# A change to a kernel

A Trainium2 kernel in raw Bass. Each change is traced through the code before it is run; then its result is given, and at the end why.

## The inputs

From the reference program:

~~~python
kernel_name = 'mk_seq_postln_d2_jaxref_r8_18b9cc'
~~~

The reference program's inputs, by name, type and shape:

~~~text
L0_attn_x: float32 [4, 1024, 128]
L0_attn_Mq: float32 [128, 512]
L0_attn_Mk: float32 [128, 512]
L0_attn_Mv: float32 [128, 128]
L0_ffn_q_w: float32 [128, 128]
L0_ffn_q_b: float32 [128]
L0_ffn_k_w: float32 [128, 64]
L0_ffn_k_b: float32 [64]
L0_ffn_v_w: float32 [128, 64]
L0_ffn_v_b: float32 [64]
L0_ffn_o_w: float32 [128, 128]
L0_ffn_o_b: float32 [128]
L0_ffn_router_w: float32 [128, 8]
L0_ffn_router_b: float32 [8]
L0_ffn_w1: float32 [8, 128, 256]
L0_ffn_b1: float32 [8, 256]
L0_ffn_w2: float32 [8, 256, 128]
L0_ffn_b2: float32 [8, 128]
L1_attn_W1: float32 [128, 128]
L1_attn_conv_w: float32 [128, 1, 3]
L1_attn_conv_b: float32 [128]
L1_attn_A: float32 [256]
L1_attn_Wb: float32 [256, 128]
L1_attn_bb: float32 [256]
L1_attn_Wc: float32 [128, 256]
L1_attn_bc: float32 [128]
L1_attn_Wd: float32 [128, 128]
L1_attn_bd: float32 [128]
L1_attn_Wdelta: float32 [256, 128]
L1_attn_bdelta: float32 [256]
L1_attn_W2: float32 [128, 128]
L1_attn_Wlast: float32 [128, 128]
L1_ffn_gate_w: float32 [8, 128]
L1_ffn_gate_b: float32 [8]
L1_ffn_w1: float32 [8, 512, 128]
L1_ffn_b1: float32 [8, 512]
L1_ffn_w2: float32 [8, 128, 512]
L1_ffn_b2: float32 [8, 128]
~~~

## The kernel

This version passes the check below. Parts that the changes do not touch are left out, as marked.

~~~python
from contextlib import ExitStack
import concourse.bass as bass
import numpy as np
from concourse import mybir
F32 = mybir.dt.float32
F32R = mybir.dt.float32r
ACT = mybir.ActivationFunctionType
ALU = mybir.AluOpType
AX = mybir.AxisListType.X
ds = bass.ds
D = 128
B, S = 4, 1024
N = B * S
TILE = 128
TILES = N // TILE
PAD = TILE
TAIL = S
BANK = 512
G = 8
EPS = 1e-5
E = 8
class Core:
    def __init__(self, nc, stack):
        self.nc, self.stack, self.sems = nc, stack, []
    def sb(self, name, shape, dt=F32, stack=None):
        return (stack or self.stack).enter_context(self.nc.sbuf_tensor(name, shape, dt))
    def ps(self, name, shape, stack):
        return stack.enter_context(self.nc.psum_tensor(name, shape, F32))
    def sem(self, name):
        self.sems.append(self.nc.alloc_semaphore(name=name))
        return self.sems[-1]
# ... lines 32 to 37 left out
    sem = core.sem(f"{name}_loaded")
    with nc.Block() as block:
        @block.sync
        def _(sp):
            for dst, src in loads:
                sp.dma_start(dst, src).then_inc(sem, 16)
            sp.wait_ge(sem, 16 * len(loads))
def layer_norm_stage(core, name, src, dst, mean_w, loads=()):
    nc = core.nc
    CH = N // BANK
    CREDIT = 2
# ... lines 49 to 63 left out
        turn = core.sem(f"{name}_turn")
# ... lines 65 to 75 left out
            def _(sp):
                for to, at in loads:
                    sp.dma_start(to, at).then_inc(loaded, 16)
                if loads:
                    sp.wait_ge(loaded, 16 * len(loads))
# ... lines 81 to 137 left out
def values_stage(core, name, xT, w_v, values, width, dve_work):
    nc = core.nc
    PER = BANK // D
    with ExitStack() as st:
        acc = core.ps(f"{name}_acc", [D, 2, PER, D], st)
        done = core.sem(f"{name}_projected")
        copied = core.sem(f"{name}_copied")
        with nc.Block() as block:
            @block.tensor
            def _(pe):
                for c in range(TILES // PER):
                    if c >= 2:
                        pe.wait_ge(copied, c - 1)
                    for t in range(PER):
                        tile = c * PER + t
                        last = nc.tensor.matmul(acc[:, c % 2, t, 0:width], xT[:, PAD + tile * TILE:PAD + (tile + 1) * TILE],
                                                w_v, start=True, stop=True)
                    last.then_inc(done, 1)
            block.vector(dve_work)
            @block.scalar
            def _(act):
                for c in range(TILES // PER):
                    act.wait_ge(done, c + 1)
                    nc.scalar.activation(values[:, c * PER:(c + 1) * PER, :],
                                         acc[:, c % 2, :, 0:width],
                                         ACT.Copy).then_inc(copied, 1)
# ... lines 164 to 180 left out
        copied = core.sem("a_copied")
# ... lines 182 to 188 left out
        y_done = core.sem("a_y_done")
        loaded = core.sem("a_loaded")
        CREDIT = G
# ... lines 192 to 198 left out
            def _(sp):
                for to, at in loads:
                    sp.dma_start(to, at).then_inc(loaded, 16)
                sp.wait_ge(loaded, 16 * len(loads))
# ... lines 203 to 318 left out
KPH = 4
GROUPS = 4
MAX_ROWS = 16
UNITS = S // TILE
BLOCKS_OF = 2 * GROUPS
BLOCKS_ALL = B * BLOCKS_OF
PAIRS = 16
# ... lines 326 to 351 left out
    for part in range(PARTS_OF):
        for kind in kinds:
# ... lines 354 to 361 left out
    CH = N // BANK
# ... lines 363 to 371 left out
        acc = core.ps("ln0_values", [D, 2, BANK], st)
# ... lines 373 to 391 left out
            def _(sp):
                sp.wait_ge(tiles.split_done, 2)
                for g in range(GROUPS):
                    spread_group(sp, tiles, 0, g, (0,), tiles.spread[g])
# ... lines 396 to 514 left out
def second_attention_order(number):
    items, pair, at = [], 0, 0
    n = number % BLOCKS_OF
    first = n % GROUPS == 0
    last = first and number > 0
    for u in range(UNITS):
        half = 0
        for kind in "EMEEMEW" if first and u == 2 else "EMEwEMEw":
# ... lines 523 to 537 left out
        if last and u in (1, 3, 6):
            items.append(("S F  O"[u - 1], None, None))
        if n in (1, 2) and u == 0 and number < BLOCKS_ALL - BLOCKS_OF:
            items.append(("P", n - 1, None))
# ... lines 542 to 548 stand in the diff
    w_group, w_out, values, split_done, spread = tiles.w_group, tiles.w_out, tiles.values, tiles.split_done, tiles.spread
    with ExitStack() as st:
        ring = core.ps("m_ring", [D, 3, BANK], st)
        acc = core.ps("m_acc", [D, BANK], st)
        pairs = core.ps("m_pairs", [D, 2, 2, BANK], st)
# ... lines 554 to 557 left out
        identr = core.sb("m_ident", [D, D], F32R, st)
# ... lines 559 to 564 left out
        ready = core.sem("m_ready")
# ... lines 566 to 568 left out
        ring_taken = core.sem("m_ring_taken")
        pair_full = core.sem("m_pair_full")
        pair_taken = core.sem("m_pair_taken")
# ... lines 572 to 577 left out
        sums_done = core.sem("m_sums_done")
        log_done = core.sem("m_log_done")
# ... lines 580 to 585 stand in the diff
        START = []
        UNIT_AT = {}
        for number, items in enumerate(ORDER):
            START.append(len(KINDS))
            for kind, which, u in items:
# ... lines 591 to 597 stand in the diff
        BY_VECTOR = [sum(kind == "C" for kind in KINDS[:at + 1]) for at in range(len(KINDS))]
        def by_scalar(at):
            return at + 1 - BY_VECTOR[at]
        with nc.Block() as block:
            @block.tensor
            def _(pe):
                def bank(at):
                    if at >= 3:
                        if KINDS[at - 3] == "C":
                            pe.wait_ge(q_ready, BY_VECTOR[at - 3])
                        else:
                            pe.wait_ge(ring_taken, by_scalar(at - 3))
# ... lines 610 to 640 left out
                def weigh(number, u, half):
# ... lines 642 to 660 left out
                def finish(f, o):
                    pe.wait_ge(sums_done, f + 1)
                    nc.tensor.matmul(o, pick, sums[:, f % 2, :], start=True, stop=True).then_inc(ring_full, 1)
# ... lines 664 to 669 stand in the diff
                        pe.wait_ge(ready, 1)
                        columns(0, ring[:, 0, :])
                for number in range(BLOCKS_ALL):
                    at = START[number]
                    for kind, which, u in ORDER[number]:
                        if kind == "M":
# ... lines 676 to 681 stand in the diff
                            o = bank(at)
                            at += 1
                            if kind == "E":
# ... lines 685 to 693 left out
                for u in (UNITS - 2, UNITS - 1):
                    for half in range(2):
# ... lines 696 to 701 stand in the diff
                    if head == HEADS[0] and UNITS * number + u >= SLOTS:
                        act.wait_ge(weighed, UNITS * number + u - SLOTS + 1)
                    nc.scalar.activation(probs[:, u % SLOTS, head, :], ring[:, bank, :], ACT.Exp,
                                         scale=0.5).then_inc(ring_taken, 1)
                def plain_copy(batch, half, bank):
                    act.wait_ge(split_done, 2 * batch - 2 + half + 1)
                    nc.scalar.activation(plain[:, half, :], ring[:, bank, :], ACT.Identity,
                                         bias=w_group[:, D:D + 1]).then_inc(ring_taken, 1)
                def take_sums(f):
                    act.wait_ge(weighed, UNITS * GROUPS * (f + 1))
                    nc.scalar.activation(sums[:, f % 2, :], acc[:, :], ACT.Copy).then_inc(sums_done, 1)
# ... lines 713 to 757 left out
            def _(dve):
# ... lines 759 to 785 left out
                for number in range(BLOCKS_ALL):
                    at = START[number]
                    for kind, which, u in ORDER[number]:
                        if kind == "M":
# ... lines 790 to 792 left out
                            if which == PAIRS - LEAD and number + 1 < BLOCKS_ALL:
                                row_maxima(number + 1)
# ... lines 795 to 800 stand in the diff
                    sp.dma_start(k[1][:, g, :].bitcast(F32), tiles.k_init[:, :].bitcast(F32)).then_inc(odd_set, 16)
                    sp.dma_start(q[1][:, g, :].bitcast(F32), xT[:, PAD + N:PAD + N + S]).then_inc(odd_set, 16)
                sp.wait_ge(odd_set, 16 * 2 * GROUPS)
                for batch in range(1, B):
                    sp.wait_ge(split_done, 2 * batch + 2)
                    for g in range(GROUPS):
                        spread_group(sp, tiles, batch, g, (0, 1), spread[g])
                for g in range(GROUPS):
                    sp.wait_ge(spread[g], SPREADS * (2 * B - 1))
            @block.gpsimd
            def _(pool):
# ... lines 812 to 839 left out
                for number in range(BLOCKS_ALL):
# ... lines 841 to 843 left out
                    if n == 0 and batch:
                        pool.wait_ge(weighed, UNITS * number)
                        stage_values(GROUPS - 1, batch)
                    if n > GROUPS and batch + 1 < B:
                        pool.wait_ge(weighed, UNITS * number)
                        stage_values(n - 1 - GROUPS, batch + 1)
                    if n % GROUPS == 0 and number:
                        normalize(number // GROUPS - 1)
# ... lines 852 to 881 stand in the diff
            return a.unsqueeze(1).broadcast_to(big)
        with nc.Block() as block:
            @block.sync
# ... lines 885 to 917 stand in the diff
                pool.wait_ge(lo_done, len(to_split))
            @block.vector
            def _(dve):
                done = [0]
                def then(instruction):
                    done[0] += 1
                    instruction.then_inc(step, 1)
                    dve.wait_ge(step, done[0])
                def reduce(out, a, op):
                    then(nc.vector.tensor_reduce(out[:, :], a[:, :, :], AX, op))
                def tt(out, a, b, op):
                    then(nc.vector.tensor_tensor(out[:, :, :], a, b, op))
                def pick_first(out, a, m, order):
                    tt(cand, a[:, :, :], wide(m), ALU.is_equal)
# ... lines 932 to 941 stand in the diff
                dve.wait_ge(exped, 1)
# ... lines 943 to 952 left out
                tt(gate, p[:, :, :], first[:, :, :], ALU.mult)
                then(nc.vector.tensor_tensor(m1[:, :], m1[:, :], m2[:, :], ALU.add))
# ... lines 955 to 1115 stand in the diff
def convolution_stage(core, x, w, vecs, xa):
    nc = core.nc
    with ExitStack() as st:
        ps = core.ps("c_ps", [D, 2, 2, BANK], st)
        x1 = core.sb("c_x1", [D, 2, S + 2], F32, st)
        left = core.sb("c_left", [D, 2, S], F32, st)
        both = core.sb("c_both", [D, 2, S], F32, st)
# ... lines 1123 to 1132 left out
            def _(pe):
                for b in range(B):
                    if b >= 2:
                        pe.wait_ge(x1_done, b - 1)
                    for h in range(2):
                        last = nc.tensor.matmul(ps[:, b % 2, h, :], w[:, W1_AT, :],
                                                x[:, b * S + h * BANK:b * S + (h + 1) * BANK], start=True, stop=True)
                    last.then_inc(projected, 1)
# ... lines 1141 to 1179 left out
    CH = N // BANK
# ... lines 1181 to 1183 left out
        def tmp(label):
            return core.sb(f"d_{label}", [D, 4, BANK], F32, st)
# ... lines 1186 to 1311 left out
            def _(pool):
                with pool.Fori(0, CH - 1, 2) as c:
                    for q in range(4):
                        pool.wait_ge(inverse_done, 2 * c + q + 5)
                        pool.wait_ge(poly_done, 2 * P * (c + 2) - 3 + q)
                        pool.wait_ge(z2_done, 2 * c + q + 1)
                        nc.gpsimd.tensor_tensor(z[:, q, :], u[:, q, :], inverse[:, q, :], ALU.mult).then_inc(z_done, 1)
# ... lines 1319 to 1329 left out
        bias = core.sb("o_bias", [D, 1], F32, st)
# ... lines 1331 to 1339 left out
        y_done = core.sem("o_y_done")
        turn = core.sem("o_turn")
        CREDIT = 2
# ... lines 1343 to 1378 left out
            def _(act):
                act.preload_act_table_set("silu_and_others")
                act.sem_inc(res_done, CREDIT)
                with act.Fori(0, B) as b:
                    for h in range(2):
                        act.wait_ge(res_ready, 2 * b + h + 1)
                        act.wait_ge(z_done, 2 * b + h + 1)
                        nc.scalar.activation(res[:, h, :], res_ps[:, h, :], ACT.Silu).then_inc(res_done, 1)
# ... lines 1387 to 1404 left out
                def finish(b):
                    for h in range(2):
                        dve.wait_ge(last_ready, 2 * b + h + 1)
                        dve.wait_ge(x_out_done, 2 * b + h + 1)
                        nc.vector.tensor_tensor(y[:, half_of(b, h)], x_out[:, h, :], last_ps[:, h, :],
                                                ALU.add).then_inc(y_done, 1)
# ... lines 1411 to 1436 left out
SORT_TILES = (N + E * (TILE - 1)) // TILE + 1
SORT_TILES += -SORT_TILES % 4
TABLE = SORT_TILES + 2
PER = BANK // D
U32 = mybir.dt.uint32
I32 = mybir.dt.int32
NEXT = 2
def sort_stage(core, src, turning, router_bias, iota, mean_w, before, resets, starts, zeros, scratch, x_tok, slots,
               tile_expert):
    nc = core.nc
    RING, THREE, WIDTH = 4, 3, D + E
    GROUPS = [range(t, min(t + THREE, TILES)) for t in range(0, TILES, THREE)]
    with ExitStack() as st:
        turned = core.ps("q_turned", [TILE, RING, BANK], st)
        earlier = core.ps("q_earlier", [TILE, 2, TILES, E], st)
        big = [TILE, TILES, E]
        def tmp(label, shape=big, dt=F32):
            return core.sb(f"q_{label}", shape, dt, st)
        x, p, left, cand = tmp("x"), tmp("p"), tmp("left"), tmp("cand")
        first, second, gate, chosen = tmp("first"), tmp("second"), tmp("gate"), tmp("chosen")
        m0, total, inv, m1, m2, r, weight, place = (tmp(n, [TILE, TILES]) for n in (
            "m0", "total", "inv", "m1", "m2", "r", "weight", "place"))
# ... lines 1459 to 1462 left out
        rows = tmp("rows", [TILE, TILES, D])
# ... lines 1464 to 1469 left out
        turned_done = core.sem("q_turned_done")
        copied = core.sem("q_copied")
# ... lines 1472 to 1479 left out
        def row(a):
            return a.unsqueeze(1).broadcast_to(big)
        with nc.Block() as block:
            @block.sync
            def _(sp):
                for c in range(SORT_TILES // 8):
                    sp.dma_start(scratch[c * 8 * TILE:(c + 1) * 8 * TILE, :].rearrange("(t p) d -> p t d", p=TILE),
                                 zeros.rearrange("p (t d) -> p t d", d=D)).then_inc(cleared, 16)
                sp.wait_ge(cleared, 16 * (SORT_TILES // 8))
# ... lines 1489 to 1505 left out
            def _(act):
                for c, tiles in enumerate(GROUPS):
                    act.wait_ge(turned_done, c + 1)
                    nc.scalar.activation(x_tok[:, tiles[0]:tiles[-1] + 1, :],
                                         groups(c, len(tiles))[:, :, 0:D], ACT.Copy).then_inc(copied, 1)
                act.wait_ge(to_exp, 1)
                nc.scalar.activation(p[:, :, :], x[:, :, :], ACT.Exp).then_inc(exped, 1)
# ... lines 1513 to 1515 left out
                def then(instruction):
                    done[0] += 1
                    instruction.then_inc(step, 1)
                    dve.wait_ge(step, done[0])
                def reduce(out, a, op):
                    then(nc.vector.tensor_reduce(out[:, :], a[:, :, :], AX, op))
                def tt(out, a, b, op):
                    then(nc.vector.tensor_tensor(out[:, :, :], a, b, op))
# ... lines 1524 to 1596 left out
def sorted_experts_stage(core, scratch, results, tile_expert, w1, w2, b2, b2_mask, select,
                         ident):
    nc = core.nc
    HIDDEN = w2.shape[2]
    REC = HIDDEN * D + HIDDEN
    LOADS = SORT_TILES // PER
    CREDIT = 2
# ... lines 1604 to 1612 left out
        selectr = core.sb("f_selectr", [D, D], F32R, st)
        turned = core.ps("f_turned", [D, 2, PER, TILE], st)
# ... lines 1615 to 1618 left out
        ready = core.sem("f_ready")
        turned_done = core.sem("f_turned_done")
        xs_done = core.sem("f_xs_done")
        weights_done = core.sem("f_weights_done")
        up_done = core.sem("f_up_done")
        low_done = core.sem("f_low_done")
        high_done = core.sem("f_high_done")
        down_done = core.sem("f_down_done")
        out_done = core.sem("f_out_done")
        stored = core.sem("f_stored")
# ... lines 1629 to 1731 left out
def gather_norm_stage(core, results, slots, x_tok, out):
    nc = core.nc
    CH = TILES // PER
    with ExitStack() as st:
# ... lines 1736 to 1751 left out
        stored = core.sem("g_stored")
# ... lines 1753 to 1756 left out
        with nc.Block() as block:
            @block.gpsimd
            def _(pool):
                for t in range(TILES):
                    nc.gpsimd.indirect_dma_start(fetched[:, t, :], None, results,
                                                 bass.IndirectOffsetOnAxis(ap=slots[:, t:t + 1], axis=0)
                                                 ).then_inc(fetched_in[t // PER], 16)
                for c in range(CH):
                    pool.wait_ge(fetched_in[c], 16 * PER)
# ... lines 1766 to 1782 left out
                def then(instruction):
                    done[0] += 1
                    instruction.then_inc(step, 1)
                    dve.wait_ge(step, done[0])
# ... lines 1787 to 1805 left out
            def _(sp):
                for c in range(CH):
                    sp.wait_ge(normed_done, c + 1)
                    sp.dma_start(out[c * PER * TILE:(c + 1) * PER * TILE, :].rearrange("(t p) d -> p t d", p=TILE),
                                 normed[:, four(c), :]).then_inc(stored, 16)
                sp.wait_ge(stored, 16 * CH)
def build(nc, a, out, scratch, results):
    with ExitStack() as stack:
        core = Core(nc, stack)
        xT = core.sb("xT", [D, PAD + N + TAIL])
        y = core.sb("y", [D, S + N + BANK])
        consts = core.sb("consts_sb", [D, a["consts"].shape[1]])
        bias_out = core.sb("bias_out", [D, 1])
# ... lines 1819 to 1824 stand in the diff
            with ExitStack() as st2:
                w_q = core.sb("w_q", [D, G // 2, TILE], F32, st2)
# ... lines 1827 to 1837 left out
                for g in range(GROUPS):
                    ahead.append((tiles.k[0][:, g, :].bitcast(F32), tiles.k_init[:, :].bitcast(F32)))
                    ahead.append((tiles.q[0][:, g, :].bitcast(F32), xT[:, PAD + N:PAD + N + S]))
# ... lines 1841 to 1867 stand in the diff
            xa = core.sb("s_xa", [D, N], F32, st)
            layer_norm_stage(core, "ln1", tokens_x, tokens_y, mean_w, [(w[:, :, :], a["s_w"]), (vecs[:, :], a["s_vecs"])])
# ... lines 1870 to 1875 left out
        with ExitStack() as st:
            w1 = core.sb("e1_w1", [D, E, 4 * D + 4], F32, st)
            w2 = core.sb("e1_w2", [D, E, 4, D], F32, st)
            b2 = core.sb("e1_b2", [D, E, D], F32, st)
            select = core.sb("e1_select", [D, D], F32, st)
# ... lines 1881 to 1895 left out
    ready = core.sem("prepared")
# ... lines 1897 to 1906 left out
    row = np.arange(D)
# ... lines 1908 to 1914 left out
def layouts(inp):
# ... lines 1916 to 1921 left out
        return np.ascontiguousarray(np.concatenate([w, w], axis=2))
# ... lines 1923 to 1931 left out
    v_init = np.zeros((1, GROUPS, UNITS, HG, 32), np.float32)
# ... lines 1933 to 1943 stand in the diff
    e1 = experts(f["L1_ffn_w1"].transpose(0, 2, 1), f["L1_ffn_b1"], f["L1_ffn_w2"].transpose(0, 2, 1),
                 f["L1_ffn_b2"], 4)
    select = np.zeros((D, E, D), np.float32)
    for e in range(E):
        select[[e, E + e], e, :] = 1.0
    iota = np.broadcast_to(np.concatenate([np.arange(1, E + 1), np.arange(E, 0, -1)]), (D, 2 * E))
    e1_b2 = np.zeros((D, E, D), np.float32)
    e1_b2[0], e1_b2[E] = f["L1_ffn_b2"], f["L1_ffn_b2"]
    row = np.arange(D)
# ... lines 1953 to 1995 left out
    results = nc.dram_tensor("sorted_results", (SORT_TILES * TILE, D), F32).ap()
# ... lines 1997 to 1999 left out
~~~

## The check

Each version is built for the chip and then run in the instruction-level simulator with its race detector on. The run must end, and the outputs must be finite and agree with the reference within bounds. A version can fail by a data race, a semaphore race, a deadlock, NaN or inf, wrong values, a read of memory that it has not written, or a refusal by the build. The simulator fills memory that was never written with NaN and refuses most reads of bytes that still belong to an earlier tile.

## Change 1, to the kernel above

~~~diff
--- before.py
+++ after.py
@@ -542,7 +542,7 @@
         if u == 6 and number + 1 < BLOCKS_ALL:
             items.append(("C", None, None))
     return items
-def second_attention_stage(core, xT, tiles, pick, ident, bias_out, mla):
+def second_attention_stage(core, xT, tiles, pick, ident, bias_out, mla, router, logits):
     nc = core.nc
     SLOTS = 4
     k, q, v_aug, plain, high, low = tiles.k, tiles.q, tiles.v_aug, tiles.plain, tiles.high, tiles.low
@@ -580,6 +580,8 @@
         inverse_done = core.sem("m_inverse_done")
         ao_done = core.sem("m_ao_done")
         turn = core.sem("m_turn")
+        routed = core.sem("m_routed")
+        logits_done = core.sem("m_logits_done")
         ORDER = [second_attention_order(number) for number in range(BLOCKS_ALL)]
         IN_RING = "EPCFO"
         KINDS = ["C"]
@@ -591,7 +593,7 @@
                 if kind in IN_RING:
                     if kind == "E":
                         UNIT_AT[number, u] = len(KINDS)
-                    elif kind in "PF":
+                    elif kind in "PFO":
                         UNIT_AT[number, kind] = len(KINDS)
                     KINDS.append(kind)
         KINDS += ["F", "O"]
@@ -664,6 +666,15 @@
                 def put_out(f, o):
                     pe.wait_ge(ao_done, f + 1)
                     nc.tensor.matmul(o, w_out[:, :], ao[:, :], start=True, stop=True).then_inc(ring_full, 1)
+                def route(f):
+                    stored = UNIT_AT[GROUPS * (f + 1), "O"] if f + 1 < BLOCKS_ALL // GROUPS else len(KINDS) - 1
+                    pe.wait_ge(ring_taken, by_scalar(stored))
+                    if f == 0:
+                        pe.wait_ge(pair_taken, PAIRS * BLOCKS_ALL)
+                    for t in range(4 * f, 4 * f + 4):
+                        last = nc.tensor.matmul(pairs[:, 0, 0, t * E:(t + 1) * E], mla[:, S + t * TILE:S + (t + 1) * TILE],
+                                                router[:, 0:E], start=True, stop=True)
+                    last.then_inc(routed, 1)
                 for pair in range(PAIRS + LEAD):
                     largest(pair)
                     if pair == PAIRS + 3:
@@ -676,6 +687,8 @@
                             pair = PAIRS * (number + 1) + LEAD + which
                             if pair < PAIRS * BLOCKS_ALL:
                                 largest(pair)
+                            elif number == BLOCKS_ALL - 1 and which % 2 == 1 and which // 2 < BLOCKS_ALL // GROUPS - 1:
+                                route(which // 2)
                         elif kind == "W":
                             weigh(number, which, u)
                         elif kind in IN_RING:
@@ -696,6 +709,7 @@
                         weigh(BLOCKS_ALL - 1, u, half)
                 finish(BLOCKS_ALL // GROUPS - 1, bank(len(KINDS) - 2))
                 put_out(BLOCKS_ALL // GROUPS - 1, bank(len(KINDS) - 1))
+                route(BLOCKS_ALL // GROUPS - 1)
             @block.scalar
             def _(act):
                 def exponential(number, head, u, bank):
@@ -795,6 +809,13 @@
                         elif kind == "C":
                             add_columns(number + 1, at % 3, at + 1)
                         at += kind in IN_RING
+                for first, last in ((0, TILES - 4), (TILES - 4, TILES)):
+                    dve.wait_ge(routed, last // 4)
+                    nc.vector.tensor_tensor(logits[:, first:last, :],
+                                            pairs[:, 0, 0, first * E:last * E].rearrange("p (t e) -> p t e", e=E),
+                                            router[:, E:2 * E].unsqueeze(1).broadcast_to([TILE, last - first, E]),
+                                            ALU.add).then_inc(logits_done, 1)
+                dve.wait_ge(logits_done, 2)
             @block.sync
             def _(sp):
                 for g in range(GROUPS):
@@ -852,30 +873,25 @@
                     if number + 1 < BLOCKS_ALL:
                         largest(number + 1)
                 normalize(BLOCKS_ALL // GROUPS - 1)
-def routing_stage(core, name, src, w_router, router_bias, iota, ident, gate_rows, loads,
-                  to_split):
+def routing_stage(core, name, x, iota, ident, rows, gate_dram, written, loads, to_split, x_in, x_parts, x_ready):
     nc = core.nc
     with ExitStack() as st:
-        logits = core.ps(f"{name}_logits", [TILE, TILES, E], st)
-        turned = core.ps(f"{name}_turned", [D, 2, BANK], st)
+        whole = core.ps(f"{name}_whole", [D, 2, BANK], st)
         big = [TILE, TILES, E]
         def tmp(label, shape=big, dt=F32):
             return core.sb(f"{name}_{label}", shape, dt, st)
-        identr = tmp("identr", [D, D], F32R)
-        x, p, left, cand = tmp("x"), tmp("p"), tmp("left"), tmp("cand")
+        p, left, cand = tmp("p"), tmp("left"), tmp("cand")
         first, second, gate = tmp("first"), tmp("second"), tmp("gate")
         m0, total, inv, m1, m2, r = (tmp(n, [TILE, TILES]) for n in ("m0", "total", "inv", "m1", "m2", "r"))
-        parts = tmp("parts", [TILE, TILES, 2 * E], F32R)
-        routed = core.sem(f"{name}_routed")
         step = core.sem(f"{name}_step")
         to_exp = core.sem(f"{name}_to_exp")
         exped = core.sem(f"{name}_exped")
-        parts_done = core.sem(f"{name}_parts_done")
-        turned_done = core.sem(f"{name}_turned_done")
-        copied = core.sem(f"{name}_copied")
         loaded = core.sem(f"{name}_loaded")
         hi_done = core.sem(f"{name}_hi_done")
         lo_done = core.sem(f"{name}_lo_done")
+        gate_done = core.sem(f"{name}_gate_done")
+        whole_done = core.sem(f"{name}_whole_done")
+        whole_copied = core.sem(f"{name}_whole_copied")
         def wide(a):
             return a[:, :].unsqueeze(2).broadcast_to(big)
         def row(a):
@@ -885,33 +901,39 @@
             def _(sp):
                 for to, at in loads:
                     sp.dma_start(to, at).then_inc(loaded, 16)
+                for c in range(TILES // 4):
+                    sp.wait_ge(whole_copied, c + 1)
+                    sp.dma_start(gate_dram[:, c * BANK:(c + 1) * BANK],
+                                 rows[:, c * BANK:(c + 1) * BANK]).then_inc(written[c], 16)
                 sp.wait_ge(loaded, 16 * len(loads))
             @block.tensor
             def _(pe):
-                for t in range(TILES):
-                    last = nc.tensor.matmul(logits[:, t, :], src[:, t * TILE:(t + 1) * TILE], w_router,
-                                            start=True, stop=True)
-                last.then_inc(routed, 1)
-                pe.wait_ge(parts_done, 1)
+                pe.wait_ge(gate_done, 1)
                 for c in range(TILES // 4):
                     if c >= 2:
-                        pe.wait_ge(copied, c - 1)
+                        pe.wait_ge(whole_copied, c - 1)
                     for t in range(4):
-                        last = nc.tensor.matmul(turned[0:2 * E, c % 2, t * TILE:(t + 1) * TILE],
-                                                parts[:, 4 * c + t, :], identr[:, :], start=True, stop=True)
-                    last.then_inc(turned_done, 1)
+                        last = nc.tensor.matmul(whole[0:E, c % 2, t * TILE:(t + 1) * TILE],
+                                                gate[:, 4 * c + t, :], ident, start=True, stop=True)
+                    last.then_inc(whole_done, 1)
             @block.scalar
             def _(act):
                 act.wait_ge(to_exp, 1)
                 nc.scalar.activation(p[:, :, :], x[:, :, :], ACT.Exp).then_inc(exped, 1)
+                act.preload_act_table_set("gelu_and_others")
+                nc.scalar.activation(x_parts[:, 0, 0, :], x_in[:, 0:BANK], ACT.Copy).then_inc(x_ready, 1)
                 for c in range(TILES // 4):
-                    act.wait_ge(turned_done, c + 1)
-                    nc.scalar.activation(gate_rows[0:2 * E, c * BANK:(c + 1) * BANK], turned[0:2 * E, c % 2, :],
-                                         ACT.Copy).then_inc(copied, 1)
+                    act.wait_ge(whole_done, c + 1)
+                    nc.scalar.activation(rows[:, c * BANK:(c + 1) * BANK], whole[0:E, c % 2, :],
+                                         ACT.Copy).then_inc(whole_copied, 1)
             @block.gpsimd
             def _(pool):
                 pool.wait_ge(loaded, 16 * len(loads))
                 for n, (weights, hi, lo) in enumerate(to_split):
+                    if n == 1:
+                        pool.wait_ge(x_ready, 1)
+                        nc.gpsimd.tensor_tensor(x_parts[:, 1, 0, :], x_in[:, 0:BANK], x_parts[:, 0, 0, :].bitcast(F32),
+                                                ALU.subtract).then_inc(x_ready, 1)
                     nc.gpsimd.tensor_copy(hi, weights).then_inc(hi_done, 1)
                     pool.wait_ge(hi_done, n + 1)
                     nc.gpsimd.tensor_tensor(lo, weights, hi.bitcast(F32), ALU.subtract).then_inc(lo_done, 1)
@@ -932,10 +954,6 @@
                     tt(cand, cand[:, :, :], row(order), ALU.mult)
                     reduce(r, cand, ALU.max)
                     tt(out, cand[:, :, :], wide(r), ALU.is_equal)
-                then(nc.vector.tensor_copy(identr[:, :], ident))
-                then(nc.vector.memset(gate_rows[:, :].bitcast(F32), 0.0))
-                dve.wait_ge(routed, 1)
-                tt(x, logits[:, :, :], row(router_bias), ALU.add)
                 reduce(m0, x, ALU.max)
                 then(nc.vector.tensor_tensor(x[:, :, :], x[:, :, :], wide(m0), ALU.subtract))
                 dve.sem_inc(to_exp, 1)
@@ -955,161 +973,147 @@
                 then(nc.vector.tensor_scalar(m1[:, :], m1[:, :], 1e-8, None, ALU.add))
                 then(nc.vector.reciprocal(inv[:, :], m1[:, :]))
                 tt(gate, gate[:, :, :], wide(inv), ALU.mult)
-                then(nc.vector.tensor_copy(parts[:, :, 0:E], gate[:, :, :]))
-                nc.vector.tensor_tensor(parts[:, :, E:2 * E], gate[:, :, :], parts[:, :, 0:E].bitcast(F32),
-                                        ALU.subtract).then_inc(parts_done, 1)
-def experts_stage(core, x_in, w1, b1, w2, b2, select, gate_rows, blocks, residual, scale, y):
+                dve.sem_inc(gate_done, 1)
+def experts_stage(core, x_in, w1, b1, w2, b2, gates, rows, gate_dram, written, x_parts, x_ready, blocks, residual, scale, y):
     nc = core.nc
     U = E * blocks
-    R = 4
     CH = N // BANK
-    CREDIT = U
-    FINISH = 4
-    LAG = 3
+    UNITS = CH * U
+    R = 6
+    HI_LATE = 2
+    LAG = 5
     PARTS = ((0, 0), (0, 1), (1, 0))
     with ExitStack() as st:
         up = core.ps("e_up", [D, R, BANK], st)
-        gate = core.ps("e_gate", [D, 2, BANK], st)
         acc = core.ps("e_acc", [D, 2, BANK], st)
-        x_parts = core.sb("e_x_parts", [D, 2, 2, BANK], F32R, st)
-        hidden = core.sb("e_hidden", [D, R, BANK], F32, st)
         gated = core.sb("e_gated", [D, R, BANK], F32, st)
         g_parts = core.sb("e_g_parts", [D, 2, R, BANK], F32R, st)
         partial = core.sb("e_partial", [D, BANK], F32, st)
-        selectr = core.sb("e_selectr", [D, E, D], F32R, st)
-        ready = core.sem("e_ready")
+        gate_in = [core.sem(f"e_gate_in{n}") for n in range(2 * E)]
         x_hi_done = core.sem("e_x_hi_done")
         x_done = core.sem("e_x_done")
-        gate_full = core.sem("e_gate_full")
         up_done = core.sem("e_up_done")
         act_done = core.sem("e_act_done")
         gated_done = core.sem("e_gated_done")
         hi_done = core.sem("e_hi_done")
         lo_done = core.sem("e_lo_done")
+        lo_by_vector = core.sem("e_lo_by_vector")
         down_done = core.sem("e_down_done")
         acc_done = core.sem("e_acc_done")
-        partial_done = core.sem("e_partial_done")
+        taken = core.sem("e_taken")
         y_done = core.sem("e_y_done")
-        turn = core.sem("e_turn")
         def tokens_of(c):
-            return slice(c * BANK, (c + 1) * BANK) if isinstance(c, int) else ds(c * BANK, BANK)
+            return slice(c * BANK, (c + 1) * BANK)
+        def place(n):
+            c, u = divmod(n, U)
+            e, f = divmod(u, blocks)
+            return c, u, e, f
         with nc.Block() as block:
+            @block.sync
+            def _(sp):
+                for c in range(CH):
+                    sp.wait_ge(written[c], 16)
+                    for e in range(E):
+                        if c >= 2:
+                            sp.wait_ge(gated_done, (c - 2) * U + (e + 1) * blocks)
+                        sp.dma_start(gates[:, c % 2, e, :],
+                                     gate_dram[e:e + 1, c * BANK:(c + 1) * BANK].partition_broadcast(D)).then_inc(
+                                         gate_in[(c * E + e) % (2 * E)], 16)
             @block.tensor
             def _(pe):
-                pe.wait_ge(ready, 1)
-                pe.sem_inc(down_done, CREDIT)
-                def chunk_of(c, p, after=True):
-                    def spread_gate(e):
-                        pe.wait_ge(gated_done, CREDIT + c * U + (e - 1) * blocks)
-                        nc.tensor.matmul(gate[:, e % 2, :], selectr[:, e, :], gate_rows[:, tokens_of(c)],
-                                         start=True, stop=True).then_inc(gate_full, 1)
-                    pe.wait_ge(x_done, c + 1)
-                    for u in range(U):
-                        e, f = divmod(u, blocks)
-                        if f == 0:
-                            spread_gate(e)
-                        pe.wait_ge(act_done, CREDIT + c * U + u - R + 1)
-                        for n, (of_w, of_x) in enumerate(PARTS):
-                            last = nc.tensor.matmul(up[:, u % R, :], w1[of_w][:, e, f, :], x_parts[:, of_x, p, :],
-                                                    start=(n == 0), stop=(n == len(PARTS) - 1))
-                        last.then_inc(up_done, 1)
-                        if u >= LAG:
-                            down(c, p, u - LAG)
-                        elif after:
-                            down(c - 1, 1 - p, U - LAG + u)
-                def down(c, p, u):
-                    e, f = divmod(u, blocks)
-                    pe.wait_ge(lo_done, CREDIT + c * U + u + 1)
-                    if u == 0:
-                        pe.wait_ge(partial_done, c + 1)
-                    for n, (of_w, of_g) in enumerate(PARTS):
-                        last = nc.tensor.matmul(acc[:, p, :], w2[of_w][:, e, f, :], g_parts[:, of_g, u % R, :],
-                                                start=(u == 0 and n == 0), stop=False)
+                def rise(n):
+                    c, u, e, f = place(n)
+                    if n == 0:
+                        pe.wait_ge(x_ready, 2)
+                    elif u == 0:
+                        pe.wait_ge(x_done, c)
+                    if n >= R:
+                        pe.wait_ge(gated_done, n - R + 1)
+                    for m, (of_w, of_x) in enumerate(PARTS):
+                        last = nc.tensor.matmul(up[:, n % R, :], w1[of_w][:, e, f, :], x_parts[:, of_x, c % 2, :],
+                                                start=(m == 0), stop=(m == len(PARTS) - 1))
+                    last.then_inc(up_done, 1)
+                def down(n):
+                    c, u, e, f = place(n)
+                    pe.wait_ge(lo_done, n + 1)
+                    if u == 0 and c >= 2:
+                        pe.wait_ge(taken, c - 1)
+                    for m, (of_w, of_g) in enumerate(PARTS):
+                        last = nc.tensor.matmul(acc[:, c % 2, :], w2[of_w][:, e, f, :], g_parts[:, of_g, n % R, :],
+                                                start=(u == 0 and m == 0), stop=False)
                     last.then_inc(down_done, 1)
                     if u == U - 1:
-                        for part in range(2):
-                            last = nc.tensor.matmul(acc[:, p, :], b2[part], gate_rows[:, tokens_of(c)], start=False,
-                                                    stop=(part == 1))
-                        last.then_inc(acc_done, 1)
-                chunk_of(0, 0, after=False)
-                with pe.Fori(1, CH - 2, 2) as c:
-                    chunk_of(c, 1)
-                    chunk_of(c + 1, 0)
-                chunk_of(CH - 1, 1)
-                for u in range(U - LAG, U):
-                    down(CH - 1, 1, u)
+                        nc.tensor.matmul(acc[:, c % 2, :], b2, rows[:, tokens_of(c)], start=False,
+                                         stop=True).then_inc(acc_done, 1)
+                for n in range(UNITS + LAG):
+                    if n < UNITS:
+                        rise(n)
+                    if n >= LAG:
+                        down(n - LAG)
             @block.scalar
             def _(act):
-                act.preload_act_table_set("gelu_and_others")
-                act.sem_inc(act_done, CREDIT)
-                with act.Fori(0, CH) as c:
-                    for u in range(U):
-                        e, f = divmod(u, blocks)
-                        act.wait_ge(up_done, c * U + u + 1)
-                        act.wait_ge(gated_done, CREDIT + c * U + u - R + 1)
-                        nc.scalar.activation(hidden[:, u % R, :], up[:, u % R, :], ACT.Gelu,
-                                             bias=b1[:, e * blocks + f:e * blocks + f + 1]).then_inc(act_done, 1)
+                def gelu(n):
+                    c, u, e, f = place(n)
+                    act.wait_ge(up_done, n + 1)
+                    nc.scalar.activation(up[:, n % R, :], up[:, n % R, :], ACT.Gelu,
+                                         bias=b1[:, e * blocks + f:e * blocks + f + 1]).then_inc(act_done, 1)
+                def high_part(n):
+                    act.wait_ge(gated_done, n + 1)
+                    if n >= R:
+                        act.wait_ge(down_done, n - R + 1)
+                    nc.scalar.activation(g_parts[:, 0, n % R, :], gated[:, n % R, :], ACT.Copy).then_inc(hi_done, 1)
+                def high_x(c):
+                    if c >= 2:
+                        act.wait_ge(up_done, (c - 1) * U)
+                    nc.scalar.activation(x_parts[:, 0, c % 2, :], x_in[:, tokens_of(c)], ACT.Copy).then_inc(x_hi_done, 1)
+                for n in range(UNITS + HI_LATE):
+                    if n < UNITS:
+                        gelu(n)
+                    if n >= HI_LATE:
+                        high_part(n - HI_LATE)
+                    if n % U == 6 and n // U + 1 < CH:
+                        high_x(n // U + 1)
             @block.vector
             def _(dve):
-                def split_x(chunk, p, n):
-                    nc.vector.tensor_scalar(x_parts[:, 0, p, :], x_in[:, chunk], 1.0, None, ALU.mult).then_inc(x_hi_done, 1)
-                    dve.wait_ge(x_hi_done, n + 1)
-                    nc.vector.tensor_tensor(x_parts[:, 1, p, :], x_in[:, chunk], x_parts[:, 0, p, :].bitcast(F32),
-                                            ALU.subtract).then_inc(x_done, 1)
-                nc.vector.tensor_copy(selectr[:, :, :], select).then_inc(ready, 1)
-                split_x(slice(0, BANK), 0, 0)
-                dve.sem_inc(gated_done, CREDIT)
-                dve.sem_inc(hi_done, CREDIT)
-                dve.sem_inc(partial_done, 2)
-                def finish(c, p):
+                def weigh(n):
+                    c, u, e, f = place(n)
+                    if f == 0:
+                        dve.wait_ge(gate_in[(c * E + e) % (2 * E)], 16 * (c // 2 + 1))
+                    dve.wait_ge(act_done, n + 1)
+                    if n >= R:
+                        dve.wait_ge(lo_done, n - R + 1)
+                        dve.wait_ge(hi_done, n - R + 1)
+                    nc.vector.tensor_tensor(gated[:, n % R, :], up[:, n % R, :], gates[:, c % 2, e, :],
+                                            ALU.mult).then_inc(gated_done, 1)
+                def finish(c):
                     dve.wait_ge(acc_done, c + 1)
-                    dve.wait_ge(y_done, c + 1)
-                    nc.vector.scalar_tensor_tensor(out=partial[:, :], in0=acc[:, p, :], scalar=scale,
+                    if c:
+                        dve.wait_ge(y_done, c)
+                    nc.vector.scalar_tensor_tensor(out=partial[:, :], in0=acc[:, c % 2, :], scalar=scale,
                                                    in1=residual[:, tokens_of(c)], op0=ALU.mult,
-                                                   op1=ALU.add).then_inc(partial_done, 1)
-                def chunk_of(c, p, after=True):
-                    for u in range(U):
-                        e, f = divmod(u, blocks)
-                        if f == 0:
-                            dve.wait_ge(gate_full, c * E + e + 1)
-                        dve.wait_ge(act_done, CREDIT + c * U + u + 1)
-                        dve.wait_ge(lo_done, CREDIT + c * U + u - R + 1)
-                        nc.vector.tensor_tensor(gated[:, u % R, :], hidden[:, u % R, :], gate[:, e % 2, :],
-                                                ALU.mult).then_inc(gated_done, 1)
-                        dve.wait_ge(gated_done, CREDIT + c * U + u + 1)
-                        dve.wait_ge(down_done, CREDIT + c * U + u - R + 1)
-                        nc.vector.tensor_scalar(g_parts[:, 0, u % R, :], gated[:, u % R, :], 1.0, None,
-                                                ALU.mult).then_inc(hi_done, 1)
-                        if u == U // 2:
-                            split_x(tokens_of(c + 1), 1 - p, c + 1)
-                        if u == FINISH and after:
-                            finish(c - 1, 1 - p)
-                chunk_of(0, 0, after=False)
-                with dve.Fori(1, CH - 2, 2) as c:
-                    chunk_of(c, 1)
-                    chunk_of(c + 1, 0)
-                chunk_of(CH - 1, 1)
-                finish(CH - 1, 1)
+                                                   op1=ALU.add).then_inc(taken, 1)
+                    dve.wait_ge(taken, c + 1)
+                    nc.vector.tensor_tensor(y[:, tokens_of(c)], partial[:, :], residual[:, tokens_of(c)],
+                                            ALU.add).then_inc(y_done, 1)
+                for n in range(UNITS + U):
+                    if n < UNITS:
+                        weigh(n)
+                    if n % U == 8 and n >= U:
+                        finish(n // U - 1)
             @block.gpsimd
             def _(pool):
-                pool.sem_inc(lo_done, CREDIT)
-                pool.sem_inc(y_done, 1)
-                def finish(c):
-                    pool.wait_ge(partial_done, c + 3)
-                    pool.sem_inc(turn, 1)
-                    nc.gpsimd.tensor_tensor(y[:, tokens_of(c)], partial[:, :], residual[:, tokens_of(c)],
-                                            ALU.add).then_inc(y_done, 1)
-                def chunk_of(c, after=True):
-                    for u in range(U):
-                        pool.wait_ge(hi_done, CREDIT + c * U + u + 1)
-                        nc.gpsimd.tensor_tensor(g_parts[:, 1, u % R, :], gated[:, u % R, :],
-                                                g_parts[:, 0, u % R, :].bitcast(F32), ALU.subtract).then_inc(lo_done, 1)
-                        if u == FINISH + 1 and after:
-                            finish(c - 1)
-                chunk_of(0, after=False)
-                with pool.Fori(1, CH) as c:
-                    chunk_of(c)
-                finish(CH - 1)
+                def low_x(c):
+                    pool.wait_ge(x_hi_done, c)
+                    nc.gpsimd.tensor_tensor(x_parts[:, 1, c % 2, :], x_in[:, tokens_of(c)],
+                                            x_parts[:, 0, c % 2, :].bitcast(F32), ALU.subtract).then_inc(x_done, 1)
+                def low_part(n):
+                    pool.wait_ge(hi_done, n + 1)
+                    nc.gpsimd.tensor_tensor(g_parts[:, 1, n % R, :], gated[:, n % R, :],
+                                            g_parts[:, 0, n % R, :].bitcast(F32), ALU.subtract).then_inc(lo_done, 1)
+                for n in range(UNITS):
+                    low_part(n)
+                    if n % U == 9 and n // U + 1 < CH:
+                        low_x(n // U + 1)
 CONV_W, CONV_B, A_COL, BB_COL, BDELTA_COL, BC_COL, BD_COL, VECS = 0, 3, 4, 6, 8, 10, 11, 12
 W1_AT, WDELTA_AT, WB_AT, WC_AT, WD_AT, W2_AT, WLAST_AT, BLOCKS = 0, 1, 3, 5, 7, 8, 9, 10
 LOG1P = (2.0, 0.66666322, 0.40024595, 0.27965158, 0.28157778)
@@ -1819,6 +1823,7 @@
         router0 = core.sb("router0", [D, 2 * E])
         turn_and_route = core.sb("turn_and_route", [D, D + 2 * E])
         iota = core.sb("iota_sb", [D, 2 * E])
+        logits = core.sb("logits", [TILE, TILES, E])
         mean_w, ident, pick = consts[:, 128:256], consts[:, 256:384], consts[:, 384:512]
         with ExitStack() as st:
             tiles = SecondTiles(core, st)
@@ -1841,27 +1846,31 @@
                 first_attention_stage(core, xT, y, w_q, w_k, values, ahead)
             tiles.add(core, st)
             entry_stage(core, y[:, S:S + N], xT[:, PAD:PAD + N], mean_w, tiles, bias_out[:, :])
-            second_attention_stage(core, xT, tiles, pick, ident, bias_out[:, :], y)
+            second_attention_stage(core, xT, tiles, pick, ident, bias_out[:, :], y, router0, logits)
         core.recycle_sems()
         tokens_x, tokens_y = xT[:, PAD:PAD + N], y[:, S:S + N]
         with ExitStack() as st:
-            w1 = core.sb("e0_w1", [D, E, 2, D], F32, st)
-            w2 = core.sb("e0_w2", [D, E, 2, D], F32, st)
             b1 = core.sb("e0_b1", [D, 2 * E], F32, st)
-            b2 = core.sb("e0_b2", [D, D], F32, st)
-            select = core.sb("e0_select", [D, E, D], F32, st)
-            gates = core.sb("e0_gates", [D, N], F32R, st)
-            loads = [(w1[:, :, :, :], a["e0_w1"]), (w2[:, :, :, :], a["e0_w2"]), (b2[:, :], a["e0_b2"]),
-                     (b1[:, :], a["e0_b1"]), (select[:, :, :], a["select"])]
+            b2 = core.sb("e0_b2", [E, D], F32, st)
+            rows = core.sb("e0_rows", [E, N], F32, st)
+            gates = core.sb("e0_gates", [D, 2, E, BANK], F32, st)
+            x_parts = core.sb("e_x_parts", [D, 2, 2, BANK], F32R, st)
+            x_ready = core.sem("e0_x_ready")
+            written = [core.sem(f"e0_written{c}") for c in range(N // BANK)]
+            gate_dram = results[0:E * N // D, :].rearrange("(e r) d -> e (r d)", e=E)
             w1_parts = [core.sb(f"e0_w1_part{n}", [D, E, 2, D], F32R, st) for n in range(2)]
             w2_parts = [core.sb(f"e0_w2_part{n}", [D, E, 2, D], F32R, st) for n in range(2)]
-            b2_parts = [core.sb(f"e0_b2_part{n}", [D, D], F32R, st)[:, :] for n in range(2)]
-            to_split = [(whole[:, :, :, :], parts[0][:, :, :, :], parts[1][:, :, :, :])
-                        for whole, parts in ((w1, w1_parts), (w2, w2_parts))] + [(b2[:, :], *b2_parts)]
-            routing_stage(core, "r0", tokens_y, router0[:, 0:E], router0[:, E:2 * E], iota, ident, gates, loads,
-                          to_split)
-            experts_stage(core, y[:, S:], w1_parts, b1, w2_parts, b2_parts, select[:, :, :], gates, 2, tokens_x, 0.3,
-                          tokens_x)
+            with ExitStack() as st2:
+                w1 = core.sb("e0_w1", [D, E, 2, D], F32, st2)
+                w2 = core.sb("e0_w2", [D, E, 2, D], F32, st2)
+                loads = [(w1[:, :, :, :], a["e0_w1"]), (w2[:, :, :, :], a["e0_w2"]), (b2[:, :], a["e0_b2"]),
+                         (b1[:, :], a["e0_b1"])]
+                to_split = [(whole[:, :, :, :], parts[0][:, :, :, :], parts[1][:, :, :, :])
+                            for whole, parts in ((w1, w1_parts), (w2, w2_parts))]
+                routing_stage(core, "r0", logits, iota, ident, rows, gate_dram, written, loads, to_split, tokens_y,
+                              x_parts, x_ready)
+            experts_stage(core, y[:, S:], w1_parts, b1, w2_parts, b2[:, :], gates, rows, gate_dram, written, x_parts,
+                          x_ready, 2, tokens_x, 0.3, tokens_x)
         with ExitStack() as st:
             w = core.sb("s_w", [D, BLOCKS, D], F32, st)
             vecs = core.sb("s_vecs", [D, VECS], F32, st)
@@ -1933,11 +1942,9 @@
     for g in range(GROUPS):
         v_init[:, g, :, :, 2 * KPH * g + KPH] = 1.0
     def experts(w1, b1, w2, b2, blocks):
-        twice = np.zeros((D, D), np.float32)
-        twice[0:E], twice[E:2 * E] = b2, b2
         return (np.ascontiguousarray(w1.reshape(E, D, blocks, D).transpose(1, 0, 2, 3)),
                 np.ascontiguousarray(b1.reshape(E * blocks, D).T),
-                np.ascontiguousarray(w2.reshape(E, blocks, D, D).transpose(2, 0, 1, 3)), twice)
+                np.ascontiguousarray(w2.reshape(E, blocks, D, D).transpose(2, 0, 1, 3)), np.ascontiguousarray(b2))
     def router(w, b):
         return np.ascontiguousarray(np.concatenate([w, np.broadcast_to(b, (D, E))], axis=1))
     e0 = experts(f["L0_ffn_w1"], f["L0_ffn_b1"], f["L0_ffn_w2"], f["L0_ffn_b2"], 2)
~~~

### Trace

1. The hunks, in order.
 - Attention signature: takes `router` and `logits`.
 - New semaphores `routed` and `logits_done`.
 - `UNIT_AT` also records "O".
 - `route(f)`: four fp32 matmuls into `pairs[:, 0, 0, t * E:(t + 1) * E]`. It is called for f = 0..6 inside block 31 and for f = 7 at the end.
 - Vector: two adds from `pairs[:, 0, 0, ...]` into `logits`.
 - Routing stage: logits matmuls and `parts` are gone. The gates are transposed into `whole`, copied to `rows` and sent by DMA to `gate_dram`; x chunk 0 is split here under `x_ready`.
 - Experts stage: unrolled, R = 6, 8 PSUM banks, gates broadcast from DRAM, `gelu` in place in PSUM.
 - Build: `logits`, `rows`, `gates`, `written`, nested `st2`. Host: `b2` becomes [E, D].

2. Names in `route`. GROUPS is 4 and BLOCKS_ALL is 32, so `UNIT_AT[GROUPS * (f + 1), "O"]` asks for 4, 8, ..., 28. `last = first and number > 0` with u = 6 gives `"S F  O"[5]` = O in exactly those blocks, so every key exists. f = 7 uses `len(KINDS) - 1`, the appended O. In block 31, `pair` is at least 512, so the `elif` is reached; odd `which` 1..13 gives f = 0..6. Tiles 4f..4f+3 run from 0 to 31. The scalar store of O into `mla` is in lines left out; the old stage read the same tokens as `src`.

3. Does `route(0)` overwrite a pair still in use? `pe.wait_ge(pair_taken, PAIRS * BLOCKS_ALL)` waits for all 512 pairs, the last of which is issued in block 30. Later routes follow it on the queue. Bank `[0, 0]` is free of old readers.

4. Operands: [128, 128] and [128, 8] fp32 give [128, 8] in PSUM. All 32 tiles take 256 columns, half of a 2 KiB bank. Every matmul is a group of its own with `start=True`; the Trainium skill's PSUM page says this clears bits in the bank, not data, so earlier columns survive.

5. The Vector reads. The first trip has first = 0, last = 28: `dve.wait_ge(routed, last // 4)` waits for 7, then reads columns 0..223. The second waits for 8 and reads 224..255. The columns match completed writes in both cases. What orders the first read with `route(7)`, which writes columns 224..255 of that same bank?

6. `route(7)` waits only on `pe.wait_ge(ring_taken, by_scalar(stored))`; its `pair_taken` wait is under `if f == 0`. `ring_taken` is raised by Scalar. The chain before it is `weighed`, `sums_done`, F and O in the ring, `ao_done`; the printed parts place these on TensorE, Scalar and Pool (`normalize`). `logits_done` is waited on only by Vector itself. In the printed code no TensorE wait follows from the first logits add. Vector's read of bank `[0, 0]` and TensorE's write of it are therefore unordered.

7. Does disjointness of columns save this? The PSUM page says a different address in the same bank and 32-partition quadrant still collides, and that synchronisation must be by bank × quadrant. Both accesses span all 128 partitions, so all four quadrants are shared. By time they are likely far apart: `routed` reaches 7 at u = 6 of block 31, while `route(7)` comes after the remaining weighing, `finish` and `put_out`. That is distance, not an order.

8. Routing stage. `x` is `logits`, written before the block ends under `dve.wait_ge(logits_done, 2)`. `whole[0:E, c % 2, ...]` takes gate [128, 8] against ident [128, 128], giving [8, 128]; reuse waits on `whole_copied`. `sem_inc(gate_done, 1)` follows a `then` that waits on `step`, so the gate has landed.

9. Is `x_ready` ambiguous? Scalar raises it to 1; Pool raises it to 2 only after `wait_ge(x_ready, 1)`. The first wait can be met only by Scalar, and TensorE waits for 2. It closes.

10. DRAM: `results` has 40 × 128 = 5120 rows and the gates use 256, viewed as [8, 4096]. Each chunk has its own `written[c]`, and `sp.wait_ge(written[c], 16)` precedes the broadcast reads. The builder's shape for `partition_broadcast` on a [1, 512] slice is not shown. `w1` and `w2` in `st2` are last read by Pool before `wait_ge(lo_done, 2)`.

11. Gate buffers. Semaphore index (c·8 + e) mod 16 serves chunks of one parity. At c = 2, e = 0 the DMA waits for `gated_done` 2, units 0 and 1; Vector had already passed its wait for 16, so the next target of 32 is unambiguous.

12. Expert rings. At n = 6 TensorE waits for `gated_done` 1, when unit 0 has left `up[0]`. At n = 20 Vector waits for `lo_done` 15 and `hi_done` 15, so both readers of `gated[2]` at n = 14 are finished. Scalar's `high_part(20)` waits for `down_done` 15, and Pool's low part follows `hi_done`. The in-place `gelu` is ordered by `up_done` before and `act_done` after.

13. Deadlock? TensorE at step n does `rise(n)` then `down(n - 5)`. `down(0)` comes after `rise(5)`, needing no freed slot. `high_part(m)` runs after `gelu(m + 2)` and needs `down(m - 6)`, issued at TensorE step m - 1. For its slot, `rise(m + 2)` needs only `weigh(m - 4)`. No cycle forms.

14. Chunk ends. `finish(0)` at Vector step 24 needs `down(15)`, at TensorE step 20. `down(32)` waits for `taken` 1. The last trip, n = 136, runs `finish(7)`. x chunk 1 is split at n = 6 and n = 9, before `rise(16)`. `high_x(2)` waits for `up_done` 16, so its buffer is free.

15. Arithmetic and PSUM: `b2` [8, 128] against `rows` [8, 512] adds the gated bias, equal to the former doubled form. `up` with 6 banks and `acc` with 2 fill all 8. The large new SBUF buffers total about 173 KB with `xT` and `y`, below the limit by tens of KiB.

16. Weighing: the experts stage traces clean. The one fault is the first logits add reading a PSUM bank that `route(7)` writes with nothing between them. It comes before the routing and experts stages. Whether it is reported depends on the detector judging order by bank rather than by bytes or by time, which leaves real room for a pass. The forecast is a data race by bank conflict.

Verdict before the run: it fails with a data race (chance of passing: 46 in 100).

### Result

The version failed with a data race.

~~~text
PsumBankConflict: PSUM bank conflict (core 0): PE WRITE(m_pairs) and the earlier DVE READ(m_pairs) both use PSUM bank 4, partitions 0-31, and nothing orders them: the earlier instruction is DVE instruction #1151 and engine PE is only synchronized with DVE instructions through #1150.
Prior Instruction I-12002 : DVE TensorTensor wait:S[m_routed]>=7 out=[dt.float32@logits_set:[[256, 128], [1, 224]]] in=[dt.float32@m_pairs_set:[[2048, 128], [1, 224]], dt.float32@router0_set+8:[[16, 128], [0, 28], [1, 8]]] op=AluOpType.add  update:S[m_logits_done]++1
Current Instruction I-8431 :  PE Matmult wait:S[m_ring_taken]>=1046 out=[dt.float32@m_pairs_set+224:[[2048, 128], [1, 8]]] in=[dt.float32@router0_set:[[16, 128], [1, 8]], dt.float32@y_set+4608:[[5632, 128], [1, 128]]] start_tensor_calc=True stop_tensor_calc=True tile_size=(128, 128) tile_position=(0, 0) 
~~~

## Trying a fix

Step 6 found this. DVE #1151 is the add waiting for `m_routed` 7 and reading 224 columns; the PE matmul at column 224 is the first of `route(7)`, waiting only for `m_ring_taken` 1046. Both use bank 4. TensorE needs `logits_done` 1 before that call.

~~~diff
--- before.py
+++ after.py
@@ -710,4 +710,5 @@
                 finish(BLOCKS_ALL // GROUPS - 1, bank(len(KINDS) - 2))
                 put_out(BLOCKS_ALL // GROUPS - 1, bank(len(KINDS) - 1))
+                pe.wait_ge(logits_done, 1)
                 route(BLOCKS_ALL // GROUPS - 1)
             @block.scalar
~~~

The first add raises `logits_done` on completion, so its read precedes all four last matmuls. It needs only `routed` 7, raised earlier on TensorE, so no cycle appears. The second add needs `routed` 8 and therefore increments after the new wait. No space is added. The remaining risk is a second fault in the rewritten routing or experts stage, such as the DRAM broadcast; their printed handshakes trace clean, which favours a pass. Chance of passing: 80 in 100.

The patched version passed the check.

The pass confirms that the missing order was the only fault this check reports; the patched version was not run on a chip. The patch cures the fault: the new wait puts the last route's four matmuls after the first add has completed. It gives up any overlap of that add with those matmuls, and keeps the early add. By the printed code, a single add after `routed` 8, with Vector's closing wait lowered to `logits_done` 1, would also do, without the early add; that form was not run.

## Why change 1 failed

The deciding rule is on the Trainium skill's PSUM page: engines must be ordered by bank and quadrant, so disjoint columns do not help. Before the change the logits had a PSUM tensor in the routing stage. One increment of `routed` followed all 32 matmuls there, and Vector's only read waited for it.

A chip would be harmed if the two accesses overlapped in time: the page reports a `PSUM_COLLISION` error and wrong read data. Whether they overlap there was not run.

The trace in hindsight. The forecast before the first run was right, and steps 5 to 7 decided it. The message settles the doubt in step 16 over "by bank rather than by bytes or by time": the check names a bank and partitions, and asks for an order between them. Step 14 calls n = 136 the last trip, but the loop runs to n = 143; 136 is only the last trip that runs `finish`. Step 2 left the store of O into `mla` to lines left out, step 6 took part of its chain from them, and step 10 left the `partition_broadcast` shape open; the patched version keeps those lines and passes.

To carry over. When a change lets one engine read part of a PSUM bank before another engine has finished writing the rest, look for a wait that orders the other engine's later writes to that bank and quadrant after the read; disjoint columns are not enough.
